# A change to a kernel

A Trainium2 kernel in raw Bass. Each change is traced through the code before it is run; then its result is given, and at the end why.

## The inputs

The reference program's inputs, by name, type and shape:

~~~text
x: float32 [2, 1024, 256]
ctx_768: float32 [2, 64, 192]
L0_xattn_Wq: float32 [256, 256]
L0_xattn_bq: float32 [256]
L0_xattn_Wk: float32 [192, 256]
L0_xattn_bk: float32 [256]
L0_xattn_Wv: float32 [192, 256]
L0_xattn_bv: float32 [256]
L0_xattn_W1: float32 [256, 512]
L0_xattn_b1: float32 [512]
L0_xattn_W2: float32 [512, 256]
L0_xattn_b2: float32 [256]
L0_ffn_wi: float32 [1024, 256]
L0_ffn_bi: float32 [1024]
L0_ffn_wo: float32 [256, 1024]
L0_ffn_bo: float32 [256]
L0_ffn_lora_A: float32 [8, 16, 256]
L0_ffn_lora_B: float32 [8, 1024, 16]
L0_ffn_gate_w: float32 [8, 256]
L0_ffn_gate_b: float32 [8]
L1_xattn_Wq: float32 [256, 256]
L1_xattn_bq: float32 [256]
L1_xattn_Wk: float32 [192, 256]
L1_xattn_bk: float32 [256]
L1_xattn_Wv: float32 [192, 256]
L1_xattn_bv: float32 [256]
L1_ffn_weight: float32 [256, 256]
L1_ffn_disha: float32 [64, 256]
~~~

## The kernel

This version passes the check below. Parts that the changes do not touch are left out, as marked.

~~~python
import numpy as np
import concourse.bass as bass
import concourse.mybir as mybir
F32 = mybir.dt.float32
F32R = mybir.dt.float32r
U32 = mybir.dt.uint32
ALU = mybir.AluOpType
ACT = mybir.ActivationFunctionType
AX = mybir.AxisListType
P = 128
BATCH, SEQ, D = 2, 1024, 256
KEYS, DC = 64, 192
HEADS = 16
HD = D // HEADS
F1 = 512
DFF, EXPERTS, RANK = 1024, 8, 16
T = 256
NT = T // P
NBLK = BATCH * SEQ // T
BPB = SEQ // T
KC = D // P
PAIRS = HEADS // 2
PW = 2 * HD
GPC = P // PW
CK = DC // 2
NF1 = F1 // P
NFF = DFF // P
GA = EXPERTS * RANK + EXPERTS
SROWS = 3 * PW + HEADS
# ... lines 30 to 34 left out
KV_S = PAIRS * P
HPC = HEADS // KC
KV_B = KC * HPC * KEYS
# ... lines 38 to 48 stand in the diff
def build(nc, io):
    sb = lambda name, shape, dt=F32: nc.alloc_sbuf_tensor(name, [shape[0], int(np.prod(shape[1:]))], dt)
# ... lines 51 to 55 left out
    def r3(t, a, lo=0, hi=None, rows=P):
        v = t[0:rows, lo:hi] if hi is not None else t[0:rows, lo:]
        return v.rearrange("p (a n) -> p a n", a=a)
# ... lines 59 to 81 left out
    wh, wl, raw = {}, {}, {}
    for n, width in WIDTHS.items():
        wh[n] = sb(n + "_h", [P, width], F32R)
        at = here()
        wl[n] = sb(n + "_l", [P, width], F32R)
        raw[n] = over("raw_" + n, [P, width], F32, at)
    WH = {n: r3(wh[n], CHUNKS[n]) for n in WIDTHS}
    WL = {n: r3(wl[n], CHUNKS[n]) for n in WIDTHS}
    def views(t, parts):
        out, at = {}, 0
        for n, width in parts:
# ... lines 93 to 101 stand in the diff
    ks = sb("ks", [SROWS, BATCH * KV_S], F32R)
    KS = r3(ks, BATCH * PAIRS, rows=SROWS)
    kb = sb("kb", [P, BATCH * KV_B], F32R)
    KB = r3(kb, BATCH * KC)
    v0 = sb("v0", [P, BATCH * D])
    g_h, g_l = sb("g_h", [P, KC * P], F32R), sb("g_l", [P, KC * P], F32R)
    G = (r3(g_h, KC), r3(g_l, KC))
    v1_h, v1_l = sb("v1_h", [P, BATCH * D], F32R), sb("v1_l", [P, BATCH * D], F32R)
    V1 = (v1_h, v1_l)
    gb = sb("gb", [P, BATCH * KEYS])
    xin, xr, xmid, xg, xn1 = (sb(n, [P, NT * D]) for n in ("xin", "xr", "xmid", "xg", "xn1"))
    XIN, XMID, XG = r3(xin, NT), r3(xmid, NT), r3(xg, NT)
    XN = {j: r3(t, NT) for j, t in ((1, xn1), (2, xn2), (3, xn3), (4, xn4))}
    XTA = pair("xta", KC, KC * T)
    QU = pair("qu", KC, KC * T)
# ... lines 117 to 121 left out
    HS, HS32 = (r3(hs_h, NF1), r3(hs_l, NF1)), r3(hs32, NF1)
    stack = sb("stack", [SROWS, PAIRS * T], F32R)
# ... lines 124 to 130 stand in the diff
    REC, O32 = r3(rec, KC), r3(o32, KC)
    lnst = {j: (sb(f"st{j}", [P, NT * 6]), sb(f"mv{j}", [P, NT * 2]), sb(f"ve{j}", [P, NT]), sb(f"nm{j}", [P, NT]),
                sb(f"rs{j}", [P, NT]), sb(f"nmr{j}", [P, NT])) for j in (1, 2, 3, 4)}
# ... lines 134 to 147 left out
    a1 = temp("a1", [CK, 2 * D + 2 * BATCH * KEYS])
    kv0 = temp("kv0", [CK, 2 * D + 2 * BATCH * 2 * KEYS])
    kv1 = temp("kv1", [CK, 2 * 2 * D])
    vrows = temp("vrows", [P, sum(n for _, n in VROWS)])
    vmask, bvrow0 = (views(vrows, VROWS)[n] for n, _ in VROWS)
    passing = temp("passing", [P, sum(n for _, n in PASSING)])
    bvrow1, wq1t = (views(passing, PASSING)[n] for n, _ in PASSING)
    kt0_h, kt0_l = temp("kt0_h", [P, KC * P], F32R), temp("kt0_l", [P, KC * P], F32R)
    kd_h, kd_l = temp("kd_h", [P, BATCH * KC * P], F32R), temp("kd_l", [P, BATCH * KC * P], F32R)
    kt1 = temp("kt1", [P, KC * P])
    v1 = temp("v1", [P, BATCH * D])
    late = temp("late", [P, 2 * D])
    CTX, CTXD, WK1, WV1 = 2 * D, 2 * D, 0, 2 * D
    dr_kd = [nc.dram_tensor(n, (P, BATCH * KC * P), F32, kind="Internal").ap() for n in ("dr_kdh", "dr_kdl")]
    psT, psI, psS, psP = (nc.alloc_psum_tensor(n, [P, 1024], F32) for n in ("psT", "psI", "psS", "psP"))
    T_, I_, S_, P_ = (lambda k, t=t: t[:, 512 * k:512 * k + 512] for t in (psT, psI, psS, psP))
    as32 = lambda ap: ap.bitcast(F32)
    x_v = io["x"].rearrange("(b p t) d -> b p t d", p=P, t=NT)
    out_v = io["out"].rearrange("(b p t) d -> b p t d", p=P, t=NT)
    S = sem
    block = nc.Block()
    with block:
        @block.sync
        def _(sp):
            def load_x(b):
                if b > 0:
                    sp.wait_ge(S("ln1_xh"), b * NT)
                    sp.wait_ge(S("xres"), b)
                sp.dma_start(XIN, x_v[b]).then_inc(S("x_in"), 16)
            def stack_q(b, r):
                half = (0, 1, 0)[r]
                sp.wait_ge(S("ql" if half else "qh"), (b + 1) * KC)
# ... lines 180 to 221 stand in the diff
            mm = nc.tensor.matmul
            def three(out, lhs, rhs, chunks, passes=range(3), start=True, stop=True, **kw):
# ... lines 224 to 243 left out
            def a_queries(b):
                if b == 0:
                    pe.wait_ge(S("lo_w"), 1)
                split_in(1, b)
                if b > 0:
                    pe.wait_ge(S("o32"), (b - 1) * KC + 1)
# ... lines 250 to 266 stand in the diff
                if b > 0:
# ... lines 268 to 271 left out
            def a_scores(b, d):
                if d == 0:
                    if b == 0:
                        pe.wait_ge(S("ks"), 16 * 3)
# ... lines 276 to 282 stand in the diff
                    last = mm(S_(d % 2)[:, k * T:(k + 1) * T], KS[:, b // BPB * PAIRS + 2 * d + k, :],
                              QS[:, 2 * d + k, :], start=True, stop=True)
                last.then_inc(S("sc"), 1)
# ... lines 286 to 291 stand in the diff
                    for c in (2 * d, 2 * d + 1):
                        rows = slice(PW * (c % GPC), PW * (c % GPC) + PW)
                        mm(P_(m)[rows, 0:T], v0[:, at + c * PW:at + (c + 1) * PW], EX[:, c, :], start=True, stop=True)
                        last = mm(P_(m)[rows, T:2 * T], ones_pair, EX[:, c, :], start=True, stop=True)
                last.then_inc(S("pv"), 1)
            def a_hidden(b, u):
                if u == 0:
                    if b == 0:
                        pe.wait_ge(S("lo_w"), 2)
# ... lines 301 to 304 left out
            def a_out(b):
                if b == 0:
                    pe.wait_ge(S("lo_wp"), 1)
# ... lines 308 to 311 left out
            def f_gate(b, h):
                if b == 0:
                    pe.wait_ge(S("lo_w"), 4)
# ... lines 315 to 320 left out
            def f_lora_transposes(b):
                pe.wait_ge(S("am"), b + 1)
                for k in range(2 * NT):
                    last = nc.tensor.transpose(T_(1)[:, k * P:(k + 1) * P], am[:, k * P:(k + 1) * P], ident)
                last.then_inc(S("amT"), 1)
            def f_base(b, u):
# ... lines 327 to 332 stand in the diff
                    pe.wait_ge(S("hid"), b * NDF + u - 1)
# ... lines 334 to 342 left out
                last.then_inc(S(signal), 1)
# ... lines 344 to 350 stand in the diff
                pe.wait_ge(S("r1"), b * NDF + u + 1)
                f_lora(b, u, 1, "second_ps")
# ... lines 353 to 359 stand in the diff
                    last.then_inc(S("x2_ps"), 1)
# ... lines 361 to 366 left out
            def c_transpose(b):
                pe.wait_ge(S("ex1"), b + 1)
                nc.tensor.transpose(T_(1)[:, 0:P], sc1[:, :], ident).then_inc(S("ex1T"), 1)
            def c_attend(b):
                pe.wait_ge(S("el"), b + 1)
                at = b // BPB * D
                for t in range(NT):
                    rows = slice(t * KEYS, (t + 1) * KEYS)
                    for q, (x, y) in enumerate(((0, 0), (1, 0), (0, 1))):
                        last = mm(T_(t)[:, 0:D], ET[x][rows, 0, :], V1[y][rows, at:at + D], start=q == 0, stop=q == 2)
# ... lines 377 to 383 stand in the diff
                last.then_inc(S("x4_ps"), 1)
            def keys0():
                pe.wait_ge(S("ld_a1"), 16)
# ... lines 387 to 391 left out
            def values(out, w_at, b):
                for k in range(2):
# ... lines 394 to 427 stand in the diff
                    f_lora_transposes(f)
# ... lines 429 to 436 stand in the diff
                    f_first(f, 0)
# ... lines 438 to 451 left out
                if C_:
# ... lines 453 to 468 stand in the diff
                if A_:
# ... lines 470 to 483 left out
                if H_:
# ... lines 485 to 492 stand in the diff
                    c_linear(c)
                if H_:
# ... lines 495 to 523 stand in the diff
        @block.scalar
        def _(act):
            A = nc.scalar.activation
            def normalise(j, b, src):
                act.wait_ge(S(f"ln{j}_nmr"), b + 1)
                for t in range(NT):
                    A(XN[j][:, t, :], src[:, t, :], ACT.Identity, scale=lnst[j][4][:, t:t + 1],
                      bias=lnst[j][5][:, t:t + 1]).then_inc(S(f"ln{j}_xh"), 1)
            def high(j, b, dst, bank):
                act.wait_ge(S(f"ln{j}_T"), b + 1)
                A(dst[0], bank.rearrange("p (c n) -> p c n", c=KC), ACT.Identity).then_inc(S(f"ln{j}_h"), 1)
            def queries(b):
                act.wait_ge(S("q_ps"), b + 1)
                for m in range(KC):
                    A(QU[0][:, m, :], P_(0)[:, m * T:(m + 1) * T], ACT.Identity,
# ... lines 539 to 545 stand in the diff
                  scale=SCALE).then_inc(S("ex"), 1)
            def attended(b, m):
                act.wait_ge(S("o32"), b * KC + m + 1)
                A(OA[0][:, m, :], O32[:, m, :], ACT.Identity).then_inc(S("oh"), 1)
# ... lines 550 to 555 left out
            def hidden_high(b, u):
                act.wait_ge(S("hs"), b * NDH + u + 1)
                A(HS[0][:, 2 * u:2 * u + 2, :], HS32[:, 2 * u:2 * u + 2, :], ACT.Identity).then_inc(S("hsh"), 1)
# ... lines 559 to 576 left out
            def weights_high(b):
                act.wait_ge(S("ex1T"), b + 1)
                A(ET[0][:, 0, :], T_(1)[:, 0:P], ACT.Identity).then_inc(S("eh"), 1)
# ... lines 580 to 582 left out
            def load(n):
                act.dma_start(raw[n][:, :], io[n]).then_inc(S("ld_" + n), 16)
            def high_weights(n):
                act.wait_ge(S("wc_sum" if n == "wc" else "ld_" + n), 1 if n == "wc" else 16)
                A(wh[n][:, :], raw[n][:, :], ACT.Identity).then_inc(S("hi_w"), 1)
            def body(a, f, c, h):
                A_, F_, C_, H_ = (v is not None for v in (a, f, c, h))
                if F_:
                    lora_high(f)
# ... lines 592 to 604 stand in the diff
                    weights_exp(c)
# ... lines 606 to 612 left out
                    sum_high(f, 0)
# ... lines 614 to 620 stand in the diff
                    sum_high(f, 1)
                    first_relu(f, 2)
                if A_:
                    attended(a, 0)
# ... lines 625 to 634 stand in the diff
                    hidden(a, 1)
                    hidden_high(a, 1)
                if H_:
# ... lines 638 to 643 stand in the diff
                    sum_high(f, 3)
                if C_:
                    normalise(4, c, X3)
                    high(4, c, XTD, T_(0))
# ... lines 648 to 653 stand in the diff
                    normalise(3, f, X2)
# ... lines 655 to 690 stand in the diff
        @block.vector
        def _(dve):
            V = nc.vector
            SUB, ADD, MULT, MAX = ALU.subtract, ALU.add, ALU.mult, ALU.max
            def norm_stats(j, b, src):
                st, mv, ve, nm = lnst[j][:4]
                for t in range(NT):
                    V.bn_stats(r3(st, NT)[:, t, :], src[:, t, :]).then_inc(S(f"ln{j}_st"), 1)
                mean_var = r3(mv, NT)
                dve.wait_ge(S(f"ln{j}_st"), (b + 1) * NT)
                for t in range(NT):
                    V.bn_aggr(mean_var[:, t, :], r3(st, NT)[:, t, :]).then_inc(S(f"ln{j}_mv"), 1)
                dve.wait_ge(S(f"ln{j}_mv"), (b + 1) * NT)
                V.tensor_scalar(nm[:, :], mean_var[:, :, 0], -1.0, None, MULT).then_inc(S(f"ln{j}_ve"), 1)
                V.tensor_scalar(ve[:, :], mean_var[:, :, 1], EPS, None, ADD).then_inc(S(f"ln{j}_ve"), 1)
            def low(j, b, dst, bank):
                dve.wait_ge(S(f"ln{j}_h"), b + 1)
                V.tensor_tensor(dst[1], bank.rearrange("p (c n) -> p c n", c=KC), as32(dst[0]), SUB).then_inc(
                    S(f"ln{j}_l"), 1)
            def queries_low(b):
                dve.wait_ge(S("qh"), (b + 1) * KC)
                for m in range(KC):
# ... lines 713 to 721 stand in the diff
                dve.wait_ge(S("rec"), b * KC + m + 1)
                V.tensor_tensor(O32[:, m, :], P_(m)[:, 0:T], REC[:, m, :], MULT).then_inc(S("o32"), 1)
            def first_residual(b):
                dve.wait_ge(S("x1_ps"), b + 1)
                dve.wait_ge(S("xres"), b + 1)
                if b > 0:
                    dve.wait_ge(S("xg"), b)
                V.tensor_tensor(xmid[:, :], P_(1), xr[:, :], ADD).then_inc(S("x1"), 1)
            def experts(b):
# ... lines 731 to 733 left out
                V.tensor_tensor(lg3, ga3[:, :, EXPERTS * RANK:GA], gbrow.unsqueeze(1).broadcast_to([P, NT, EXPERTS]),
                                ADD).then_inc(S("lg"), 1)
# ... lines 736 to 793 left out
            def weights_low(b):
                dve.wait_ge(S("eh"), b + 1)
                V.tensor_tensor(ET[1][:, 0, :], T_(1)[:, 0:P], as32(ET[0][:, 0, :]), SUB).then_inc(S("el"), 1)
            def third_residual(b):
                dve.wait_ge(S("p1"), b + 1)
                dve.wait_ge(S("rec1"), b + 1)
                for t in range(NT):
                    V.scalar_tensor_tensor(out=X3[:, t, :], in0=T_(t)[:, 0:D], scalar=rec1[:, t:t + 1],
                                           in1=X2[:, t, :], op0=MULT, op1=ADD).then_inc(S("x3"), 1)
            def fourth_residual(b):
# ... lines 804 to 806 left out
                V.tensor_tensor(x4[:, :], T_(0), x3[:, :], ADD).then_inc(S("x4"), 1)
            def body(a, f, c, h):
# ... lines 809 to 816 stand in the diff
                    dve.wait_ge(S("x_in"), (h + 1) * 16)
                    norm_stats(1, h, XIN)
# ... lines 819 to 828 left out
                if A_:
# ... lines 830 to 835 stand in the diff
                    dve.wait_ge(S("x3"), (c + 1) * NT)
# ... lines 837 to 845 stand in the diff
                    row_max(h, 0)
# ... lines 847 to 850 left out
                if C_:
# ... lines 852 to 859 stand in the diff
                    norm_stats(3, f, X2)
                if C_:
                    fourth_residual(c)
                if A_:
# ... lines 864 to 875 stand in the diff
                        kd[:, :].rearrange("p (b m h k) -> p b m h k", b=BATCH, m=KC, h=2)[:, :, m],
                        as32(kt[:, m * P:(m + 1) * P]).rearrange("p (b k) -> p b k", b=BATCH).unsqueeze(2).broadcast_to(
                            [P, BATCH, 2, KEYS]),
                        pmask.unsqueeze(1).unsqueeze(3).broadcast_to([P, BATCH, 2, KEYS]), MULT).then_inc(S(signal), 1)
            def first_values(b, bank):
                dve.wait_ge(S("v0_ps"), b + 1)
                at = slice(b * D, (b + 1) * D)
# ... lines 883 to 898 stand in the diff
                low_weights("wc")
# ... lines 900 to 903 left out
            dve.wait_ge(S("kt0_h"), KC)
            for m in range(KC):
# ... lines 906 to 934 stand in the diff
                     i + 1 if i + 1 < NBLK else None)
        @block.gpsimd
        def _(pool):
            G_ = nc.gpsimd
            def scale(j, b):
                _, _, ve, nm, rs, nmr = lnst[j]
                pool.wait_ge(S(f"ln{j}_ve"), (b + 1) * 2)
                G_.tensor_tensor(rs[:, :], ve[:, :], mhalf[:, :], ALU.pow).then_inc(S(f"ln{j}_rs"), 1)
                pool.wait_ge(S(f"ln{j}_rs"), b + 1)
                G_.tensor_tensor(nmr[:, :], nm[:, :], rs[:, :], ALU.mult).then_inc(S(f"ln{j}_nmr"), 1)
            def attended_low(b, m):
                pool.wait_ge(S("oh"), b * KC + m + 1)
                G_.tensor_tensor(OA[1][:, m, :], O32[:, m, :], as32(OA[0][:, m, :]), ALU.subtract).then_inc(S("ol"), 1)
# ... lines 948 to 957 left out
            def gated(b):
# ... lines 959 to 963 left out
                G_.tensor_tensor(xg[:, :], xg[:, :], xmid[:, :], ALU.add).then_inc(S("xg"), 1)
            def residual(b):
# ... lines 966 to 968 left out
                G_.tensor_tensor(r3(xr, NT), XIN, b2row.unsqueeze(1).broadcast_to([P, NT, D]), ALU.add).then_inc(
                    S("xres"), 1)
            def body(a, f, c, h):
# ... lines 972 to 974 left out
                if F_:
                    if f == 0:
                        pool.wait_ge(S("crow"), 1)
                    gated(f)
# ... lines 979 to 991 stand in the diff
                    sum_low(f, 2)
# ... lines 993 to 995 left out
                if H_:
# ... lines 997 to 1018 stand in the diff
                    KB[:, KC + m, :].rearrange("p (h k) -> p h k", h=8),
# ... lines 1020 to 1030 stand in the diff
    def rows(a):
        a = np.asarray(a)
# ... lines 1033 to 1035 left out
        return a.reshape(2, CK, a.shape[1]).transpose(1, 0, 2).reshape(CK, -1)
    def col(v):
# ... lines 1038 to 1046 stand in the diff
        "ident": np.eye(P, dtype=np.float32),
        "vmask": (p[:, None] // KEYS == (c[None, :] // HD) % 2).astype(np.float32),
# ... lines 1049 to 1056 left out
    side = lambda parts: np.concatenate(parts, axis=1)
    ct = np.asarray(ctx_768).reshape(BATCH * KEYS, DC).T.reshape(2, CK, BATCH, KEYS).transpose(1, 0, 2, 3)
    arrays = {
        "x": np.asarray(x).reshape(BATCH * SEQ, D),
        "a1": side([crows(w["L0_xattn_Wk"]), ct.reshape(CK, -1)]),
# ... lines 1062 to 1071 stand in the diff
        "lb": np.asarray(w["L0_ffn_lora_B"]).transpose(0, 2, 1).reshape(EXPERTS * RANK, DFF),
        "wi": rows(np.asarray(w["L0_ffn_wi"]).T), "wo": rows(np.asarray(w["L0_ffn_wo"]).T),
# ... lines 1074 to 1076 left out
    io, feeds = {}, {}
    for n in IN:
        feeds[f"in_{n}"] = np.ascontiguousarray(arrays[n])
        io[n] = nc.dram_tensor(f"in_{n}", feeds[f"in_{n}"].shape, F32, kind="ExternalInput").ap()
    io["out"] = nc.dram_tensor("out", (BATCH * SEQ, D), F32, kind="ExternalOutput").ap()
# ... lines 1082 to 1084 left out
~~~

## The check

Each version is built for the chip and then run in the instruction-level simulator with its race detector on. The run must end, and the outputs must be finite and agree with the reference within bounds. A version can fail by a data race, a semaphore race, a deadlock, NaN or inf, wrong values, a read of memory that it has not written, or a refusal by the build. The simulator fills memory that was never written with NaN and refuses most reads of bytes that still belong to an earlier tile. The race detector takes semaphore waits and drains, with what follows from them, as order. Queue order serves between TensorE's matmuls and transposes, except in the row-tile case below; on another engine it does not order a compute instruction's write after an earlier compute instruction's read, whatever the distance. It also counts as data races, when nothing orders them, two engines on one PSUM bank and 32-partition quadrant, reads included; two matmuls from different row tiles of one tiling mode into one bank and quadrant; and two Pool instructions in which different Q7 cores both read or both write the same 16 partitions, the cores being counted from each operand's start partition. A wait on an engine's compute instruction covers its earlier compute instructions. Most reads of SBUF or PSUM bytes last written under another tensor's name are refused, padding included.

## Change 1, to the kernel above

~~~diff
--- before.py
+++ after.py
@@ -38,11 +38,9 @@
 WIDTHS = {"wq": KC * D, "ga": KC * GA, "w1": KC * F1, "w2": NF1 * D, "lb": DFF, "wi": KC * DFF, "wo": NFF * D,
           "wc": KC * D}
 CHUNKS = {"wq": KC, "ga": KC, "w1": KC, "w2": NF1, "lb": 1, "wi": KC, "wo": NFF, "wc": KC}
-HIGH_ORDER = ["wq", "w1", "w2", "wi", "lb", "ga", "wo", "wc"]
-LOW_ORDER = ["wq", "w1", "lb", "ga", "wc"]
-LOW_ORDER_POOL = ["w2", "wi", "wo"]
-KEPT = [("ident", P), ("cols", 20), ("kmask", 8), ("pmask", 2), ("ones_pair", PW), ("b2row", D), ("gbrow", EXPERTS),
-        ("eid", P)]
+HIGH_ORDER = ["wq", "w1", "w2", "wi", "ga", "lb", "wo", "wc"]
+FIRST = [("ident", P), ("cols", 20), ("kmask", 8), ("pmask", 2)]
+KEPT = [("ones_pair", PW), ("b2row", D), ("gbrow", EXPERTS), ("eid", P)]
 VROWS = [("vmask", D), ("bvrow0", D)]
 PASSING = [("bvrow1", D), ("wq1t", KC * D)]
 BQ, B1, BI, BK0, BK1, BQ1 = 0, 2, 6, 14, 16, 18
@@ -93,9 +91,10 @@
             out[n] = t[:, at:at + width]
             at += width
         return out
+    first = sb("first", [P, sum(n for _, n in FIRST)])
     kept = sb("kept", [P, sum(n for _, n in KEPT)])
-    k_ = views(kept, KEPT)
-    ident, cols, kmask, pmask, ones_pair, b2row, gbrow, eid = (k_[n] for n, _ in KEPT)
+    ident, cols, kmask, pmask = (views(first, FIRST)[n] for n, _ in FIRST)
+    ones_pair, b2row, gbrow, eid = (views(kept, KEPT)[n] for n, _ in KEPT)
     nbi = sb("nbi", [P, NFF])
     crow = sb("crow", [P, D])
     mhalf = sb("mhalf", [P, NT])
@@ -124,7 +123,6 @@
     QS = r3(stack, PAIRS, rows=SROWS)
     mx = sb("mx", [P, NT * HEADS])
     MX = r3(mx, NT)
-    mxT = sb("mxT", [HEADS, T], F32R)
     ex = sb("ex", [P, PAIRS * T])
     EX = r3(ex, PAIRS)
     rec, o32 = sb("rec", [P, KC * T]), sb("o32", [P, KC * T])
@@ -180,42 +178,44 @@
                 for g in range(GPC):
                     dst = stack[PW * r:PW * r + PW, :].rearrange("p (m g n) -> p m g n", m=KC, g=GPC)[:, :, g, :]
                     sp.dma_start(as32(dst), as32(QU[half][PW * g:PW * g + PW, :, :])).then_inc(S(f"qstack{r}"), 16)
-            def stack_m(b):
-                sp.wait_ge(S("mxT"), b + 1)
-                sp.dma_start(as32(r3(stack, PAIRS, rows=SROWS)[3 * PW:SROWS, :, :]),
-                             as32(mxT[:, :]).unsqueeze(1).broadcast_to([HEADS, PAIRS, T])).then_inc(S("mstack"), 16)
             def keys_out(hl):
                 sp.wait_ge(S("kd_h" if hl == 0 else "kd_l"), KC)
                 sp.dma_start(dr_kd[hl], as32((kd_h, kd_l)[hl][:, :])).then_inc(S(f"kd_out{hl}"), 16)
             def keys_in(hl, r):
                 sp.dma_start(as32(ks[PW * r:PW * r + PW, :]).rearrange("p (m g n) -> p m g n", g=GPC, n=P),
                              dr_kd[hl].rearrange("(g p) (m n) -> p m g n", g=GPC, n=P)).then_inc(S("ks"), 16)
+            def load(n):
+                sp.dma_start(raw[n][:, :], io[n]).then_inc(S("ld_" + n), 16)
             load_x(0)
-            sp.dma_start(a1[:, :], io["a1"]).then_inc(S("ld_a1"), 16)
+            sp.dma_start(first[:, :], io["first"]).then_inc(S("ld_first"), 16)
             sp.dma_start(kept[:, :], io["kept"]).then_inc(S("ld_kept"), 16)
-            sp.dma_start(ex[3 * PW:SROWS, :], io["ind"]).then_inc(S("ld_ind"), 16)
+            sp.dma_start(kv0[:, :], io["kv0"]).then_inc(S("ld_kv0"), 16)
+            sp.dma_start(vrows[:, :], io["vrows"]).then_inc(S("ld_vrows"), 16)
             keys_out(0)
             load_x(1)
-            keys_out(1)
             sp.wait_ge(S("kd_out0"), 16)
             keys_in(0, 0)
             keys_in(0, 1)
+            keys_out(1)
+            stack_q(0, 0)
             sp.wait_ge(S("kd_out1"), 16)
             keys_in(1, 2)
-            stack_q(0, 0)
             stack_q(0, 1)
-            stack_m(0)
-            sp.dma_start(raw["lb"][:, :], io["lb"]).then_inc(S("ld_lb"), 16)
-            sp.dma_start(raw["wo"][:, :], io["wo"]).then_inc(S("ld_wo"), 16)
+            load("w2")
+            load("ga")
+            load("wi")
+            load("lb")
+            load("wo")
             sp.dma_start(late[:, :], io["late"]).then_inc(S("ld_late"), 16)
-            sp.dma_start(raw["wc"][:, :], io["wc"]).then_inc(S("ld_wc"), 16)
+            sp.dma_start(kv1[:, :], io["kv1"]).then_inc(S("ld_kv1"), 16)
+            sp.dma_start(passing[:, :], io["passing"]).then_inc(S("ld_passing"), 16)
+            load("wc")
             for b in range(1, NBLK):
                 if b > 1:
                     load_x(b)
                 stack_q(b, 0)
                 stack_q(b, 2)
                 stack_q(b, 1)
-                stack_m(b)
             sp.wait_ge(S("stored"), 16 * NBLK)
         @block.tensor
         def _(pe):
@@ -250,17 +250,17 @@
                 for m in range(KC):
                     last = three(P_(0)[:, m * T:(m + 1) * T], w("wq", m * P), x_of(XTA), range(KC))
                 last.then_inc(S("q_ps"), 1)
-            def a_row_scores(b, t):
+            def a_row_scores(b, t, bank=S_):
                 if t == 0:
                     pe.wait_ge(S("qh"), (b + 1) * KC)
                     if b % BPB == 0:
                         pe.wait_ge(S(f"kb{b // BPB}"), 1)
                     if b > 0:
                         pe.wait_ge(S("hs"), b * NDH)
-                else:
+                elif b > 0:
                     pe.wait_ge(S("mx"), b * NT + t)
                 for m in range(KC):
-                    last = mm(S_(m), QU[0][:, m, t * P:(t + 1) * P], KB[:, b // BPB * KC + m, :], start=True, stop=True)
+                    last = mm(bank(m), QU[0][:, m, t * P:(t + 1) * P], KB[:, b // BPB * KC + m, :], start=True, stop=True)
                 last.then_inc(S("row_sc"), 1)
             def a_max_transposes(b):
                 pe.wait_ge(S("mx"), (b + 1) * NT)
@@ -276,7 +276,7 @@
                         pe.wait_ge(S("ks_ind"), 1)
                     for r in range(3):
                         pe.wait_ge(S(f"qstack{r}"), (b + 1) * 16 * GPC)
-                    pe.wait_ge(S("mstack"), (b + 1) * 16)
+                    pe.wait_ge(S("mstack"), b + 1)
                 if d >= 2:
                     pe.wait_ge(S("ex"), b * DPAIRS + d - 1)
                 for k in range(2):
@@ -286,6 +286,7 @@
             def a_attend(b, m):
                 if m == 0 and b % BPB == 0:
                     pe.wait_ge(S("v0_ready"), b // BPB + 1)
+                    pe.wait_ge(S("ld_kept"), 16)
                 at = b // BPB * D
                 for d in (2 * m, 2 * m + 1):
                     pe.wait_ge(S("ex"), b * DPAIRS + d + 1)
@@ -327,6 +328,7 @@
                 if u == 0:
                     if b == 0:
                         pe.wait_ge(S("lo_wp"), 2)
+                        pe.wait_ge(S("lo_w"), 3)
                     else:
                         pe.wait_ge(S("x2"), b * NT)
                 if u >= 2:
@@ -344,7 +346,7 @@
             def f_first(b, u):
                 if u == 0:
                     if b == 0:
-                        pe.wait_ge(S("lo_w"), 3)
+                        pe.wait_ge(S("lo_w"), 5)
                     pe.wait_ge(S("atl"), b + 1)
                 f_lora(b, u, 0, "first_ps")
             def f_second(b, u):
@@ -353,7 +355,7 @@
             def f_out(b, t, passes=range(3)):
                 if t == 0:
                     if b == 0:
-                        pe.wait_ge(S("lo_wp"), 3)
+                        pe.wait_ge(S("lo_wp"), 4)
                     pe.wait_ge(S("hidl"), (b + 1) * NDF)
                 last = three(I_(0)[:, t * D:(t + 1) * D], x_of((HH, HL), t * P, P), w("wo", 0, D), range(NFF), passes)
                 if t == NT - 1 and 2 in passes:
@@ -377,7 +379,7 @@
                 last.then_inc(S("p1"), 1)
             def c_linear(b):
                 if b == 0:
-                    pe.wait_ge(S("lo_w"), 5)
+                    pe.wait_ge(S("lo_w"), 6)
                 split_in(4, b)
                 for t in range(NT):
                     last = three(T_(0)[:, t * D:(t + 1) * D], x_of(XTD, t * P, P), w("wc", 0, D), range(KC))
@@ -394,34 +396,36 @@
                     o = CTXD + k * 2 * P + b * P
                     last = mm(out, kv0[:, o:o + P], w_at[:, k * D:(k + 1) * D], start=k == 0, stop=k == 1)
                 return last
+            def constant_row():
+                pe.wait_ge(S("ld_wo"), 16)
+                for f in range(NFF):
+                    last = mm(T_(0)[:, 0:D], cols[:, BI + f:BI + f + 1].broadcast_to([P, P]),
+                              raw["wo"][:, f * D:(f + 1) * D], start=f == 0, stop=f == NFF - 1)
+                last.then_inc(S("crow_ps"), 1)
             def keys1():
                 pe.wait_ge(S("ld_kv1"), 16)
-                pe.wait_ge(S("kt0_l"), KC)
                 for m in range(KC):
                     for k in range(2):
                         last = mm(I_(0)[:, m * P:(m + 1) * P], kv1[:, WK1 + k * D + m * P:WK1 + k * D + (m + 1) * P],
                                   a1[:, CTX + k * P:CTX + (k + 1) * P], start=k == 0, stop=k == 1)
                 last.then_inc(S("kt1_ps"), 1)
+            def values1():
+                for b in range(BATCH):
+                    last = values(I_(1)[:, b * D:(b + 1) * D], kv1[:, WV1:WV1 + 2 * D], b)
+                last.then_inc(S("v1_ps"), 1)
             def folded_keys():
                 pe.wait_ge(S("kt1"), 1)
+                pe.wait_ge(S("crow"), 1)
                 pe.wait_ge(S("ld_passing"), 16)
                 for m in range(KC):
                     for k in range(KC):
-                        last = mm(I_(0)[:, m * P:(m + 1) * P], wq1t[:, k * D + m * P:k * D + (m + 1) * P],
+                        last = mm(T_(0)[:, m * P:(m + 1) * P], wq1t[:, k * D + m * P:k * D + (m + 1) * P],
                                   kt1[:, k * P:(k + 1) * P], start=k == 0, stop=k == 1)
                 last.then_inc(S("g_ps"), 1)
-                pe.wait_ge(S("v0"), 1)
                 for k in range(KC):
-                    last = mm(I_(1)[:, 0:P], cols[:, BQ1 + k:BQ1 + k + 1].broadcast_to([P, P]),
+                    last = mm(I_(0)[:, 0:P], cols[:, BQ1 + k:BQ1 + k + 1].broadcast_to([P, P]),
                               kt1[:, k * P:(k + 1) * P], start=k == 0, stop=k == 1)
                 last.then_inc(S("gb_ps"), 1)
-            def constant_row():
-                pe.wait_ge(S("ld_wo"), 16)
-                pe.wait_ge(S("v0"), 2)
-                for f in range(NFF):
-                    last = mm(T_(0)[:, 0:D], cols[:, BI + f:BI + f + 1].broadcast_to([P, P]),
-                              raw["wo"][:, f * D:(f + 1) * D], start=f == 0, stop=f == NFF - 1)
-                last.then_inc(S("crow_ps"), 1)
             def body(a, f, c, h):
                 A_, F_, C_, H_ = (v is not None for v in (a, f, c, h))
                 if F_:
@@ -429,8 +433,6 @@
                 if A_:
                     a_scores(a, 0)
                     a_scores(a, 1)
-                if a == 0:
-                    folded_keys()
                 if C_:
                     c_scores(c)
                 if F_:
@@ -453,16 +455,12 @@
                     c_attend(c)
                 if A_:
                     a_attend(a, 1)
-                if a == 0:
-                    constant_row()
                 if F_:
                     f_first(f, 2)
                     f_base(f, 3)
                     f_second(f, 2)
                     f_first(f, 3)
                 if H_:
-                    if a == 0:
-                        pe.wait_ge(S("v1"), 1)
                     if C_:
                         pe.wait_ge(S("x3"), (c + 1) * NT)
                     transposes(1, h, T_(1))
@@ -485,8 +483,14 @@
                     a_row_scores(h, 1)
                 if F_:
                     f_out(f, 1, (0,))
+                if a == 0:
+                    constant_row()
+                    keys1()
+                    values1()
                 if A_:
                     transposes(2, a, T_(1))
+                if a == 0:
+                    folded_keys()
                 if F_:
                     f_out(f, 1, (1, 2))
                 if C_:
@@ -495,29 +499,28 @@
                     a_max_transposes(h)
                 if A_:
                     f_gate(a, h)
+                    if a == 0:
+                        pe.wait_ge(S("v1"), 1)
+                        pe.wait_ge(S("gb"), 1)
                     f_base(a, 0)
                     f_base(a, 1)
                 if F_:
                     if f == 0:
-                        pe.wait_ge(S("crow"), 1)
+                        pe.wait_ge(S("g_l"), 1)
                     if C_:
                         pe.wait_ge(S("x4"), c + 1)
                     transposes(3, f, T_(0))
             keys0()
-            pe.wait_ge(S("ld_kept"), 16)
+            pe.wait_ge(S("ld_first"), 16)
             transposes(1, 0, T_(1))
             a_queries(0)
             a_row_scores(0, 0)
+            pe.wait_ge(S("kt0_l"), KC)
+            a_row_scores(0, 1, I_)
             pe.wait_ge(S("ld_kv0"), 16)
-            values(I_(1)[:, 0:D], kv0, 0).then_inc(S("v0_ps"), 1)
-            a_row_scores(0, 1)
+            for b in range(BATCH):
+                values(T_(0)[:, b * D:(b + 1) * D], kv0, b).then_inc(S("v0_ps"), 1)
             a_max_transposes(0)
-            values(T_(0)[:, 0:D], kv0, 1).then_inc(S("v0_ps"), 1)
-            keys1()
-            pe.wait_ge(S("ln1_l"), 1)
-            for b in range(BATCH):
-                last = values(T_(1)[:, b * D:(b + 1) * D], kv1[:, WV1:WV1 + 2 * D], b)
-            last.then_inc(S("v1_ps"), 1)
             for i in range(NBLK + 2):
                 body(i if i < NBLK else None, i - 1 if 1 <= i <= NBLK else None, i - 2 if i >= 2 else None,
                      i + 1 if i + 1 < NBLK else None)
@@ -539,7 +542,8 @@
                       bias=cols[:, BQ + m:BQ + m + 1]).then_inc(S("qh"), 1)
             def maxima(b):
                 act.wait_ge(S("mxT_ps"), b + 1)
-                A(mxT[:, :], P_(1)[0:HEADS, 0:T], ACT.Identity).then_inc(S("mxT"), 1)
+                A(QS[3 * PW:SROWS, :, :], P_(1)[0:HEADS, 0:T].unsqueeze(1).broadcast_to([HEADS, PAIRS, T]),
+                  ACT.Identity).then_inc(S("mstack"), 1)
             def exps(b, d):
                 act.wait_ge(S("sc"), b * DPAIRS + d + 1)
                 A(EX[:, 2 * d:2 * d + 2, :], S_(d % 2).rearrange("p (k n) -> p k n", k=2), ACT.Exp,
@@ -592,13 +596,6 @@
                 if A_:
                     exps(a, 0)
                     exps(a, 1)
-                if a == 0:
-                    act.wait_ge(S("v1"), 1)
-                    A(v1_h[:, :], v1[:, :], ACT.Identity).then_inc(S("v1_h"), 1)
-                    act.wait_ge(S("g_ps"), 1)
-                    A(g_h[:, :], I_(0)[:, 0:KC * P], ACT.Identity).then_inc(S("g_h"), 1)
-                    act.wait_ge(S("gb_ps"), 1)
-                    A(gb[:, :], I_(1)[:, 0:P], ACT.Identity).then_inc(S("gb"), 1)
                 if F_:
                     first_relu(f, 0)
                 if C_:
@@ -614,7 +611,7 @@
                 if A_:
                     exps(a, 3)
                 if a == 0:
-                    high_weights("wi")
+                    high_weights("w2")
                 if H_:
                     normalise(1, h, XIN)
                 if F_:
@@ -625,10 +622,10 @@
                     attended(a, 1)
                 if F_:
                     first_relu(f, 3)
-                if a == 0:
-                    high_weights("lb")
                 if H_:
                     high(1, h, XTA, T_(1))
+                if a == 0:
+                    high_weights("wi")
                 if A_:
                     hidden(a, 0)
                     hidden_high(a, 0)
@@ -638,6 +635,7 @@
                     queries(h)
                 if a == 0:
                     high_weights("ga")
+                    high_weights("lb")
                     high_weights("wo")
                 if F_:
                     sum_high(f, 2)
@@ -648,6 +646,11 @@
                 if A_:
                     normalise(2, a, XMID)
                     high(2, a, XTF, T_(1))
+                if a == 0:
+                    act.wait_ge(S("g_ps"), 1)
+                    A(g_h[:, :], T_(0)[:, 0:KC * P], ACT.Identity).then_inc(S("g_h"), 1)
+                    act.wait_ge(S("gb_ps"), 1)
+                    A(gb[:, :], I_(0)[:, 0:P], ACT.Identity).then_inc(S("gb"), 1)
                 if H_:
                     maxima(h)
                 if F_:
@@ -655,36 +658,31 @@
                 if A_:
                     sorted_exps(a)
                 if a == 0:
+                    act.wait_ge(S("v1"), 1)
+                    A(v1_h[:, :], v1[:, :], ACT.Identity).then_inc(S("v1_h"), 1)
                     high_weights("wc")
                 if F_:
                     high(3, f, XTC, T_(0))
                 if C_:
                     store(c)
+            act.dma_start(a1[:, :], io["a1"]).then_inc(S("ld_a1"), 16)
             load("wq")
-            act.dma_start(kv0[:, :], io["kv0"]).then_inc(S("ld_kv0"), 16)
-            act.dma_start(vrows[:, :], io["vrows"]).then_inc(S("ld_vrows"), 16)
             load("w1")
-            act.dma_start(kv1[:, :], io["kv1"]).then_inc(S("ld_kv1"), 16)
             high_weights("wq")
-            normalise(1, 0, XIN)
             act.wait_ge(S("kt0_ps"), 1)
-            act.wait_ge(S("ld_kept"), 16)
+            act.wait_ge(S("ld_first"), 16)
             for m in range(KC):
                 A(kt0_h[:, m * P:(m + 1) * P], I_(0)[:, m * P:(m + 1) * P], ACT.Identity,
                   bias=cols[:, BK0 + m:BK0 + m + 1]).then_inc(S("kt0_h"), 1)
+            normalise(1, 0, XIN)
             high(1, 0, XTA, T_(1))
             queries(0)
             act.wait_ge(S("qh"), KC)
             for g in range(GPC):
                 dst = stack[2 * PW:3 * PW, :].rearrange("p (m g n) -> p m g n", m=KC, g=GPC)[:, :, g, :]
                 act.dma_start(as32(dst), as32(QU[0][PW * g:PW * g + PW, :, :])).then_inc(S("qstack2"), 16)
-            load("w2")
-            act.dma_start(passing[:, :], io["passing"]).then_inc(S("ld_passing"), 16)
-            load("ga")
-            load("wi")
             high_weights("w1")
             maxima(0)
-            high_weights("w2")
             for i in range(NBLK + 2):
                 body(i if i < NBLK else None, i - 1 if 1 <= i <= NBLK else None, i - 2 if i >= 2 else None,
                      i + 1 if i + 1 < NBLK else None)
@@ -713,9 +711,9 @@
                     V.scalar_tensor_tensor(out=QU[1][:, m, :], in0=P_(0)[:, m * T:(m + 1) * T],
                                            scalar=cols[:, BQ + m:BQ + m + 1], in1=as32(QU[0][:, m, :]),
                                            op0=ADD, op1=SUB).then_inc(S("ql"), 1)
-            def row_max(b, t):
+            def row_max(b, t, ps=psS):
                 dve.wait_ge(S("row_sc"), b * NT + t + 1)
-                V.reduce_max(MX[:, t, :], psS[:, :].rearrange("p (h k) -> p h k", h=HEADS), AX.X).then_inc(S("mx"), 1)
+                V.reduce_max(MX[:, t, :], ps[:, :].rearrange("p (h k) -> p h k", h=HEADS), AX.X).then_inc(S("mx"), 1)
             def attended(b, m):
                 dve.wait_ge(S("pv"), b * KC + m + 1)
                 V.reciprocal(REC[:, m, :], P_(m)[:, T:2 * T]).then_inc(S("rec"), 1)
@@ -809,8 +807,6 @@
                 A_, F_, C_, H_ = (v is not None for v in (a, f, c, h))
                 if F_:
                     lora_low(f)
-                if a == 0:
-                    folded()
                 if C_:
                     weights_shift(c)
                 if H_:
@@ -830,6 +826,8 @@
                     attended(a, 1)
                 if H_:
                     low(1, h, XTA, T_(1))
+                if a == 0:
+                    low_weights("wi", 1, 2)
                 if F_:
                     hidden_sum(f, 2)
                 if C_:
@@ -837,9 +835,6 @@
                     norm_stats(4, c, X3)
                 if F_:
                     hidden_sum(f, 3)
-                if a == 0:
-                    low_weights("lb")
-                    low_weights("ga")
                 if H_:
                     queries_low(h)
                 if H_:
@@ -852,8 +847,13 @@
                     low(4, c, XTD, T_(0))
                 if H_:
                     row_max(h, 1)
+                if a == 0:
+                    low_weights("ga")
+                    constant()
                 if A_:
                     low(2, a, XTF, T_(1))
+                if a == 0:
+                    low_weights("lb")
                 if F_:
                     second_residual(f)
                     dve.wait_ge(S("x2"), (f + 1) * NT)
@@ -864,12 +864,13 @@
                     experts(a)
                     gates(a)
                 if a == 0:
-                    constant()
+                    folded()
                 if F_:
                     low(3, f, XTC, T_(0))
-            def low_weights(n):
+            def low_weights(n, k=0, parts=1):
                 dve.wait_ge(S("hi_w"), HIGH_ORDER.index(n) + 1)
-                V.tensor_tensor(wl[n][:, :], raw[n][:, :], as32(wh[n][:, :]), SUB).then_inc(S("lo_w"), 1)
+                at = slice(k * WIDTHS[n] // parts, (k + 1) * WIDTHS[n] // parts)
+                V.tensor_tensor(wl[n][:, at], raw[n][:, at], as32(wh[n][:, at]), SUB).then_inc(S("lo_w"), 1)
             def diagonal(kd, kt, signal):
                 for m in range(KC):
                     V.tensor_tensor(
@@ -883,16 +884,23 @@
                 V.tensor_tensor(v0[:, at], bank[:, 0:D], bvrow0, ADD).then_inc(S("v0"), 1)
                 dve.wait_ge(S("v0"), b + 1)
                 V.tensor_tensor(v0[:, at], v0[:, at], vmask, MULT).then_inc(S("v0_ready"), 1)
-            def folded():
-                dve.wait_ge(S("v1_h"), 1)
-                V.tensor_tensor(v1_l[:, :], v1[:, :], as32(v1_h[:, :]), SUB).then_inc(S("v1_l"), 1)
-                dve.wait_ge(S("g_h"), 1)
-                V.tensor_tensor(g_l[:, :], I_(0)[:, 0:KC * P], as32(g_h[:, :]), SUB).then_inc(S("g_l"), 1)
             def constant():
                 dve.wait_ge(S("crow_ps"), 1)
                 dve.wait_ge(S("ld_late"), 16)
                 V.scalar_tensor_tensor(out=crow[:, :], in0=late[:, 0:D], scalar=2.0, in1=T_(0)[:, 0:D],
                                        op0=MULT, op1=ADD).then_inc(S("crow"), 1)
+                dve.wait_ge(S("kt1_ps"), 1)
+                V.tensor_tensor(r3(kt1, KC), I_(0)[:, 0:KC * P].rearrange("p (m n) -> p m n", m=KC),
+                                cols[:, BK1:BK1 + KC].unsqueeze(2).broadcast_to([P, KC, P]), ADD).then_inc(S("kt1"), 1)
+                dve.wait_ge(S("ld_passing"), 16)
+                dve.wait_ge(S("v1_ps"), 1)
+                V.tensor_tensor(r3(v1, BATCH), I_(1).rearrange("p (b n) -> p b n", b=BATCH),
+                                bvrow1.unsqueeze(1).broadcast_to([P, BATCH, D]), ADD).then_inc(S("v1"), 1)
+            def folded():
+                dve.wait_ge(S("g_h"), 1)
+                V.tensor_tensor(g_l[:, :], T_(0)[:, 0:KC * P], as32(g_h[:, :]), SUB).then_inc(S("g_l"), 1)
+                dve.wait_ge(S("v1_h"), 1)
+                V.tensor_tensor(v1_l[:, :], v1[:, :], as32(v1_h[:, :]), SUB).then_inc(S("v1_l"), 1)
                 dve.wait_ge(S("ld_wc"), 16)
                 V.tensor_tensor(r3(raw["wc"], KC), r3(raw["wc"], KC),
                                 late[:, D:2 * D].unsqueeze(1).broadcast_to([P, KC, D]), ADD).then_inc(S("wc_sum"), 1)
@@ -906,29 +914,22 @@
                 V.scalar_tensor_tensor(out=kt0_l[:, m * P:(m + 1) * P], in0=I_(0)[:, m * P:(m + 1) * P],
                                        scalar=cols[:, BK0 + m:BK0 + m + 1], in1=as32(kt0_h[:, m * P:(m + 1) * P]),
                                        op0=ADD, op1=SUB).then_inc(S("kt0_l"), 1)
+            diagonal(kd_h, kt0_h, "kd_h")
             low(1, 0, XTA, T_(1))
-            diagonal(kd_h, kt0_h, "kd_h")
             V.tensor_tensor(r3(kb, BATCH * KC)[:, 0:KC, :].rearrange("p m (h k) -> p m h k", h=8),
                             as32(kt0_h[:, :]).rearrange("p (m b k) -> p m b k", m=KC, b=BATCH)[:, :, 0].unsqueeze(
                                 2).broadcast_to([P, KC, 8, KEYS]),
                             kmask.unsqueeze(1).unsqueeze(3).broadcast_to([P, KC, 8, KEYS]), MULT).then_inc(S("kb0"), 1)
             dve.wait_ge(S("kt0_l"), KC)
             diagonal(kd_l, kt0_l, "kd_l")
+            V.tensor_scalar(nbi[:, :], cols[:, BI:BI + NFF], -1.0, None, MULT).then_inc(S("nbi"), 1)
             queries_low(0)
             row_max(0, 0)
+            row_max(0, 1, psI)
             dve.wait_ge(S("ld_vrows"), 16)
-            first_values(0, I_(1))
-            row_max(0, 1)
+            first_values(0, T_(0)[:, 0:D])
             low_weights("w1")
-            first_values(1, T_(0))
-            dve.wait_ge(S("kt1_ps"), 1)
-            V.tensor_tensor(r3(kt1, KC), I_(0)[:, 0:KC * P].rearrange("p (m n) -> p m n", m=KC),
-                            cols[:, BK1:BK1 + KC].unsqueeze(2).broadcast_to([P, KC, P]), ADD).then_inc(S("kt1"), 1)
-            dve.wait_ge(S("ld_passing"), 16)
-            dve.wait_ge(S("v1_ps"), 1)
-            V.tensor_tensor(r3(v1, BATCH), T_(1).rearrange("p (b n) -> p b n", b=BATCH),
-                            bvrow1.unsqueeze(1).broadcast_to([P, BATCH, D]), ADD).then_inc(S("v1"), 1)
-            V.tensor_scalar(nbi[:, :], cols[:, BI:BI + NFF], -1.0, None, MULT).then_inc(S("nbi"), 1)
+            first_values(1, T_(0)[:, D:2 * D])
             dve.wait_ge(S("nbi"), 1)
             for i in range(NBLK + 2):
                 body(i if i < NBLK else None, i - 1 if 1 <= i <= NBLK else None, i - 2 if i >= 2 else None,
@@ -979,13 +980,15 @@
                     sum_low(f, 0)
                     sum_low(f, 1)
                 if a == 0:
-                    low_weights("wi", 2)
+                    low_weights("w2", 0, 1)
                 if A_:
                     attended_low(a, 0)
                     attended_low(a, 1)
                 if A_:
                     hidden_low(a, 0)
                     hidden_low(a, 1)
+                if a == 0:
+                    low_weights("wi", 0, 2)
                 if C_:
                     scale(4, c)
                 if F_:
@@ -997,22 +1000,24 @@
                     residual(h)
                 if a == 0:
                     pool.wait_ge(S("crow_ps"), 1)
-                    low_weights("wo", 2)
+                    low_weights("wo", 0, 2)
+                    low_weights("wo", 1, 2)
                 if F_:
                     scale(3, f)
-            def low_weights(n, parts):
+            def low_weights(n, k, parts):
                 pool.wait_ge(S("hi_w"), HIGH_ORDER.index(n) + 1)
-                for k in range(parts):
-                    at = slice(k * WIDTHS[n] // parts, (k + 1) * WIDTHS[n] // parts)
-                    last = G_.tensor_tensor(wl[n][:, at], raw[n][:, at], as32(wh[n][:, at]), ALU.subtract)
-                last.then_inc(S("lo_wp"), 1)
-            pool.wait_ge(S("ld_ind"), 16)
-            G_.tensor_copy(ks[3 * PW:SROWS, :], ex[3 * PW:SROWS, :]).then_inc(S("ks_ind"), 1)
-            pool.wait_ge(S("ks_ind"), 1)
+                at = slice(k * WIDTHS[n] // parts, (k + 1) * WIDTHS[n] // parts)
+                G_.tensor_tensor(wl[n][:, at], raw[n][:, at], as32(wh[n][:, at]), ALU.subtract).then_inc(S("lo_wp"), 1)
             pool.wait_ge(S("mhalf"), 1)
             scale(1, 0)
             pool.wait_ge(S("ld_kept"), 16)
             residual(0)
+            pool.wait_ge(S("ld_first"), 16)
+            pool.wait_ge(S("xres"), 1)
+            G_.tensor_scalar(ks[3 * PW:SROWS, :].rearrange("p (b h k) -> p b h k", b=BATCH, h=HEADS),
+                             ident[0:HEADS, 0:HEADS].unsqueeze(1).unsqueeze(3).broadcast_to(
+                                 [HEADS, BATCH, HEADS, KEYS]), -1.0, None, ALU.mult).then_inc(S("ks_ind"), 1)
+            pool.wait_ge(S("ks_ind"), 1)
             pool.wait_ge(S("kt0_h"), KC)
             for m in range(KC):
                 last = G_.tensor_tensor(
@@ -1020,11 +1025,11 @@
                     as32(kt0_h[:, m * P + KEYS:(m + 1) * P]).unsqueeze(1).broadcast_to([P, 8, KEYS]),
                     kmask.unsqueeze(2).broadcast_to([P, 8, KEYS]), ALU.mult)
             last.then_inc(S("kb1"), 1)
-            low_weights("w2", 1)
             for i in range(NBLK + 2):
                 body(i if i < NBLK else None, i - 1 if 1 <= i <= NBLK else None, i - 2 if i >= 2 else None,
                      i + 1 if i + 1 < NBLK else None)
-IN = ["x", "a1", "kept", "wq", "kv0", "vrows", "kv1", "passing", "ind", "w1", "w2", "ga", "lb", "late", "wi", "wo", "wc"]
+IN = ["x", "a1", "first", "kept", "wq", "kv0", "vrows", "kv1", "passing", "w1", "w2", "ga", "lb", "late", "wi", "wo",
+      "wc"]
 def kernel(x, ctx_768, **w):
     import concourse.bacc as bacc
     from concourse.bass_utils import run_bass_kernel_spmd
@@ -1038,9 +1043,7 @@
         return np.asarray(v).reshape(-1, P).T
     def every(v):
         return np.broadcast_to(np.asarray(v)[None, :], (P, v.shape[0]))
-    p, c, key = np.arange(P), np.arange(D), np.arange(KV_S)
-    ind = np.zeros((HEADS, KV_S), np.float32)
-    ind[2 * (key // P) + (key % P) // KEYS, key] = -1.0
+    p, c = np.arange(P), np.arange(D)
     small = {
         "kmask": (p[:, None] // HD == np.arange(8)[None, :]).astype(np.float32),
         "pmask": (p[:, None] // HD % 2 == np.arange(2)[None, :]).astype(np.float32),
@@ -1062,10 +1065,10 @@
         "kv0": side([crows(w["L0_xattn_Wv"]), np.concatenate([ct, ct], axis=3).reshape(CK, -1)]),
         "kv1": side([crows(w["L1_xattn_Wk"]), crows(w["L1_xattn_Wv"])]),
         "vrows": side([small[n] for n, _ in VROWS]),
+        "first": side([small[n] for n, _ in FIRST]),
         "kept": side([small[n] for n, _ in KEPT]),
         "passing": side([small[n] for n, _ in PASSING]),
         "late": side([every(w["L0_ffn_bo"]), np.concatenate([np.asarray(w["L1_ffn_disha"])] * 2, axis=0)]),
-        "ind": np.tile(ind, (1, BATCH)),
         "wq": rows(w["L0_xattn_Wq"]), "w1": rows(w["L0_xattn_W1"]), "w2": rows(w["L0_xattn_W2"]),
         "ga": rows(np.concatenate([np.asarray(w["L0_ffn_lora_A"]).reshape(EXPERTS * RANK, D),
                                    np.asarray(w["L0_ffn_gate_w"])], axis=0).T),
~~~

### Trace

1. The diff, hunk by hunk.
- Constants: `HIGH_ORDER` puts "ga" before "lb". `LOW_ORDER` and `LOW_ORDER_POOL` go. `KEPT` splits into `FIRST` (158 columns) and `KEPT`.
- Buffers: `first` is added, `mxT` dropped.
- SP: `stack_m` removed, loads reordered, with w2, ga, wi, kv1 and passing now on SP.
- PE: `a_row_scores` takes a bank function; `mstack` counts by 1; wait constants change for `lo_w` and `lo_wp`; `keys1` and `values1` move into the body of block 0, where `constant_row` and `folded_keys` now come later. In the prologue both `values` groups go to `T_(0)`.
- ACT: `maxima` writes `stack` rows 96 to 111 directly; weight splits and the g/gb/v1 copies move.
- DVE: `row_max` takes a PSUM tensor; `first_values` reads halves of `T_(0)`; `constant` and `folded` are rewritten; wi is half split here.
- Pool: `low_weights` takes a part index; `ks_ind` is computed from `ident`.
- Host: `ind` goes, `first` arrives.

2. Do the weight counts still match? ACT issues wq, w1 in the prologue, then w2, wi, ga, lb, wo, wc, equal to the new `HIGH_ORDER`. DVE visibly increments `lo_w` for w1, half of wi, ga, lb, wc. The wq call lies in left-out lines, and `a_queries` still waits for 1. That gives 1 wq, 2 w1, 3 wi, 4 ga, 5 lb, 6 wc. PE waits 2 in `a_hidden`, 3 in `f_base`, 4 in `f_gate`, 5 in `f_first`, 6 in `c_linear`. Pool gives 1 w2, 2 wi half, 3 and 4 wo halves, against waits of 1, 2 and 4. All agree.

3. `raw` and `wl` share one address. Can one half of wi clobber the other's input? The slices are columns 0:1024 and 1024:2048, both after `hi_w` reaches 4. For wo, the PE read in `constant_row` precedes the Pool split through `pool.wait_ge(S("crow_ps"), 1)`. Disjoint or ordered.

4. `ks_ind`: output `ks[96:112]`, viewed as 2 x 16 x 64 = 2048 columns; input `ident[0:16, 0:16]` broadcast to the same shape, times -1.0. Key column h*64+k of each batch gets -1 on row h, as the old `ind` did. Both operands start on legal quadrants and have three free dims. By counting from the start partition, Q7 core 0 writes partitions 96 to 111, which core 6 serves in full-width instructions. `pool.wait_ge(S("xres"), 1)` before it and `pool.wait_ge(S("ks_ind"), 1)` after it separate the neighbours. `ident` is loaded under `ld_first`, waited there.

5. `maxima`: input `P_(1)[0:16, 0:256]` broadcast over 8 pairs, output `stack` rows 96:112, 2048 elements. Does block h overwrite rows still read by block a's scores? ACT passed `exps(a, 3)` earlier in that body, whose `sc` wait covers the last score pair. The new value is published by `mstack`, with `pe.wait_ge(S("mstack"), b + 1)`: 1 for block 0, 2 for block 1, 8 for the last. The next attention writes to `P_(1)` follow an `ex` wait, and ACT's `ex` comes after `maxima`. Ordered.

6. Prologue banks for row scores. `a_row_scores(0, 0)` fills `S_(0)` and `S_(1)`. `a_row_scores(0, 1, I_)` skips the `mx` wait because b is 0, and writes `I_(0)` and `I_(1)`. Old users of `I_(0)` are the ACT `kt0_h` reads and DVE `kt0_l` reads. `pe.wait_ge(S("kt0_l"), KC)` covers the second, and DVE's own `kt0_h` wait covers the first. `row_max(0, 1, psI)` waits `row_sc` at 2. This part holds.

7. Next on PE, after `ld_kv0`:
`for b in range(BATCH): values(T_(0)[:, b * D:(b + 1) * D], kv0, b).then_inc(S("v0_ps"), 1)`.
`T_(0)` is columns 0:512 of `psT`, 2048 bytes, one bank. Group 0 writes bytes 0:1024 of it on 128 partitions, and group 1 writes bytes 1024:2048 on the same partitions. `v0_ps` becomes 1 after group 0 and 2 after group 1, with no wait between the groups.

8. On DVE: `first_values(0, T_(0)[:, 0:D])` waits `v0_ps` at `b + 1` = 1, then `V.tensor_tensor(v0[:, at], bank[:, 0:D], bvrow0, ADD)` reads the lower half of the bank. Is this read ordered with group 1's two matmuls? Its earlier waits are `row_sc` at 1 and 2 and `ld_vrows`. The two `row_sc` increments come from matmuls before group 0, and the DMA says nothing of PE. `v0_ps` at 1 proves only group 0. In the other direction, PE waits for neither `v0` nor `v0_ready` before group 1; the first such wait is in `a_attend`, later.

9. Could disjoint columns excuse it? The Trainium skill's PSUM page says the rule goes by bank and 32-partition quadrant, not by address, and that a TensorE write against a VectorE read at disjoint columns raises the collision error. All four quadrants are shared here. The former code put group 0 in `I_(1)` and group 1 in `T_(0)`, so the read and the second group had separate banks. That separation is gone. DVE may often arrive late because it runs `row_max(0, 1, psI)` first, but lateness is no semaphore order. The pair is a race.

10. The second read, `first_values(1, T_(0)[:, D:2 * D])`, waits for 2 and follows both groups. `constant_row` later rewrites `T_(0)`; its `v0` wait was removed. `a_row_scores(1, 0)` in that body has waited for `hs`, which ScalarE increments after its wait for `o32`, a DVE product issued after the prologue, which covers both reads. No further conflict there.

11. Does a cycle stop the run before this point? SP issues `first`, `kept`, `kv0`, `vrows` ahead of `keys_out(0)`, and ACT issues a1, wq and w1. PE needs `qh`, `kb0` and `kt0_l`. DVE gives `kt0_l`, then `kd_h`, then `low`, then `kb0`, with ACT's `queries(0)` following `high(1, 0)`. No engine waits on something behind itself, so group 1 and the DVE read are both reached.

12. Body 0, briefly: `constant_row`, `keys1`, `values1` feed DVE `constant`, which yields `crow`, `kt1`, `v1`. `folded_keys` waits `kt1` and `crow`, ACT copies g and gb, and `f_gate` on PE precedes the waits for `v1` and `gb`. No cycle appears. Placement of the `temp` buffers is in left-out lines and is not judged. Space changes little: `first` takes over 158 columns from `kept`, and `mxT` goes.

13. Ranking: the only fault found is the unordered pair on bank `T_(0)` in the prologue, present on every schedule as missing order and met before any output. Forecast: the race detector should report TensorE's second `values` group against VectorE's `first_values(0)` read, a PSUM bank conflict.

Verdict before the run: it fails with a data race (chance of passing: 4 in 100).

### Result

The version failed with a data race.

~~~text
PsumBankConflict: PSUM bank conflict (core 0): DVE READ(psT) and the earlier PE WRITE(psT) both use PSUM bank 0, partitions 0-31, and nothing orders them: the earlier instruction is PE instruction #28 and engine DVE is only synchronized with PE instructions through #26.
Prior Instruction I-273 :  PE Matmult out=[dt.float32@psT_set+256:[[1024, 128], [1, 256]]] in=[dt.float32@kv0_60_set+256:[[1024, 96], [1, 256]], dt.float32@kv0_60_set+896:[[1024, 96], [1, 128]]] start_tensor_calc=False stop_tensor_calc=True tile_size=(128, 128) tile_position=(0, 0)  update:S[v0_ps]++1
Current Instruction I-3708 : DVE TensorTensor wait:S[v0_ps]>=1 out=[dt.float32@v0_set:[[512, 128], [1, 256]]] in=[dt.float32@psT_set:[[1024, 128], [1, 256]], dt.float32@vrows_62_set+256:[[512, 128], [1, 256]]] op=AluOpType.add  update:S[v0]++1
~~~

## Why change 1 failed

Another version passed the same check. Against the failing version:

~~~diff
--- before.py
+++ after.py
@@ -879,7 +879,7 @@
                             [P, BATCH, 2, KEYS]),
                         pmask.unsqueeze(1).unsqueeze(3).broadcast_to([P, BATCH, 2, KEYS]), MULT).then_inc(S(signal), 1)
             def first_values(b, bank):
-                dve.wait_ge(S("v0_ps"), b + 1)
+                dve.wait_ge(S("v0_ps"), BATCH)
                 at = slice(b * D, (b + 1) * D)
                 V.tensor_tensor(v0[:, at], bank[:, 0:D], bvrow0, ADD).then_inc(S("v0"), 1)
                 dve.wait_ge(S("v0"), b + 1)
~~~

`values` writes batch 0 to columns 0:256 of `T_(0)` and batch 1 to columns 256:512 of the same 2 KiB bank. Each group is two matmuls ending in one `v0_ps` increment, and nothing holds the second group back. In `first_values(0, T_(0)[:, 0:D])` VectorE waits only for `v0_ps` at 1, which covers batch 0's pair. The message fits: VectorE is ordered after PE through #26, while #28 is the last matmul of batch 1, writing `psT_set+256`. The read starts at `psT_set` and needs none of those bytes, yet shares bank 0.

The deciding rule is in the message and in the Trainium skill's PSUM page: two engines on one bank and 32-partition quadrant conflict even at disjoint columns.

The repair waits for `v0_ps` at `BATCH`, which is 2, before either read. Both groups have then completed, so it cures this pair. In the original kernel batch 0 went to `I_(1)` and batch 1 to `T_(0)`; separate banks protected the same wait value.

A chip can be harmed too if the accesses overlap in time: the skill page gives error 1004 and mostly wrong data for colliding reads. That this kernel's timing makes them overlap is not run.

The trace in hindsight. The forecast was right, and by the right cause. Steps 7 to 9 decided it: one bank, increments to 1 and 2, a read released at 1, and the two banks of the former code. Step 8's list of earlier VectorE waits is partial; the others printed, such as `kt0_l` and `qh`, rest on PE work before the `values` groups, and the message's #26 confirms the limit. Step 10's order for `constant_row` relies on where `hs` is incremented and where `a_row_scores(h, 0)` is called, both left out; step 2's count for wq relies on an unprinted call. The pass of the version with the wait at `BATCH` settles, for the simulator, the doubts of steps 2 to 6 and 10 to 12. The trace named no second fault.

To carry over. When a change packs outputs that had separate PSUM banks into one bank, check that each read by another engine is ordered with every TensorE group that writes that bank on a shared quadrant, the read waiting for the group or the group for the read, not just with the group whose columns it reads.
